# A change to a kernel

A Trainium2 kernel in raw Bass for eight cores. Each change is traced through the code before it is run; then its result is given, and at the end why.

## The inputs

From the reference program:

~~~python
kernel_name = 'mk_seq_preln_d2_jaxref_1024_0c33b2'
~~~

The reference program's inputs, by name, type and shape, before any split over the cores:

~~~text
L0_attn_x: float32 [8, 2048, 1024]
L0_attn_Wqkv: float32 [3072, 1024]
L0_attn_bqkv: float32 [3072]
L0_attn_Wo: float32 [1024, 1024]
L0_attn_bo: float32 [1024]
L0_ffn_W1: float32 [4096, 1024]
L0_ffn_b1: float32 [4096]
L0_ffn_W2: float32 [1024, 4096]
L0_ffn_b2: float32 [1024]
L1_attn_Wq: float32 [1024, 256]
L1_attn_Wk: float32 [1024, 256]
L1_attn_Wv: float32 [1024, 1024]
L1_attn_Wo: float32 [1024, 1024]
L1_ffn_w_gate: int32 [3072, 1024]
L1_ffn_w_up: int32 [3072, 1024]
L1_ffn_w_down: int32 [1024, 3072]
~~~

## The kernel

This version passes the check below. Parts that the changes do not touch are left out, as marked.

~~~python
import itertools
import math
from contextlib import ExitStack
import numpy as np
import concourse.bass as bass
import concourse.mybir as mybir
from concourse.bass_utils import run_bass_kernel_spmd
F32 = mybir.dt.float32
BF16 = mybir.dt.bfloat16
I32 = mybir.dt.int32
AF = mybir.ActivationFunctionType
AL = mybir.AluOpType
AX = mybir.AxisListType
D = 1024
NFC = 8
FF = 4096
# ... lines 17 to 30 left out
def host_prepare(inputs):
# ... lines 32 to 43 left out
    H["wo0"] = _tile_km(np.asarray(inputs["L0_attn_Wo"], f32).T)
# ... lines 45 to 62 left out
def build_program(T=2048):
    NT = T // 512
    NTT = T // 128
# ... lines 66 to 69 left out
    NKT = T // 128
# ... lines 71 to 74 left out
    NB = 8 * NT
    nc = bass.Bass("TRN2", target_bir_lowering=False)
    st = ExitStack()
    dram = {"x": nc.dram_tensor("x", [128, NFC * T], F32, kind="ExternalInput").ap()}
    for nm, shp, dt in [
        ("wq0", [8, 128, 1024], F32), ("wk0", [8, 128, 1024], F32), ("wv0", [128, 8 * 1024], F32),
        ("bq0", [128, 8], F32), ("bk0", [128, 8], F32), ("bv0", [128, 8], F32),
        ("wo0", [128, 8 * 1024], F32), ("bo0", [128, 8], F32),
# ... lines 83 to 88 left out
    ]:
        dram[nm] = nc.dram_tensor(nm, shp, dt, kind="ExternalInput").ap()
    dram["out"] = nc.dram_tensor("out", [128, NFC * T], F32, kind="ExternalOutput").ap()
    dram["w1b"] = nc.dram_tensor("w1b", [NFC, 128, FF], BF16, kind="Internal").ap()
    dram["w2b"] = nc.dram_tensor("w2b", [NK0, 128, D], BF16, kind="Internal").ap()
    dram["den"] = nc.dram_tensor("den", [NB, 1024], F32, kind="Internal").ap()
    dram["rden"] = nc.dram_tensor("rden", [NB, 1024], F32, kind="Internal").ap()
    def sem(name):
        return st.enter_context(nc.semaphore(name))
    def sbuf(name, shp, dt, stk=st):
        return stk.enter_context(nc.sbuf_tensor(name, shp, dt))
# ... lines 100 to 103 left out
    ONES_F = sbuf("ONES_F", [128, 128], F32)
    ONES_M = sbuf("ONES_M", [128, 128], BF16)
    BLK = sbuf("BLK", [128, 128], BF16)
    TRIL = sbuf("TRIL", [128, 128], BF16)
    IDN = sbuf("IDN", [128, 128], BF16)
    IOTA = sbuf("IOTA", [128, 128], F32)
    BQ = sbuf("BQ", [128, 8], F32)
    BQ8 = sbuf("BQ8", [128, 8], F32)
    BK = sbuf("BK", [128, 8], F32)
    BV = sbuf("BV", [128, 8], BF16)
    BO = sbuf("BO", [128, 8], F32)
    BO2 = sbuf("BO2", [128, 8], F32)
    B1 = sbuf("B1", [128, NK0], F32)
    B2 = sbuf("B2", [128, 8], F32)
# ... lines 118 to 124 stand in the diff
    RS1 = sbuf("RS1", [128, 1], F32)
    THRV = sbuf("THRV", [128, 2], F32)
    X = sbuf("X", [128, NFC * T], F32)
    place = [nc.sbuf_base - 4 * NFC * T]
    def at(name, cols, dt, off=None):
        o = place[0] if off is None else off
        t = nc.alloc_sbuf_tensor_at(name, [128, cols], dt, offset=o)
        if off is None:
            place[0] = o + cols * (2 if dt is BF16 else 4)
        return t
    V0 = at("V0", NTT * 8 * 192, BF16)
    QP = [at(f"QP{i}", T, BF16) for i in range(2)]
    KP = [at(f"KP{i}", T, BF16) for i in range(2)]
    assert place[0] == nc.sbuf_base
    o_y = place[0]
    Y = at("Y0", NFC * T, BF16)
# ... lines 141 to 148 stand in the diff
    WTB = [at(f"WTB{i}", 1024, BF16) for i in range(4)]
    QS = at("QS", T, BF16)
    KS = at("KS", T, BF16)
    WQP = [at(f"WQP{i}", 1024, BF16) for i in range(2)]
    WKP = [at(f"WKP{i}", 1024, BF16) for i in range(2)]
    o_wv = place[0]
    WV = [at(f"WV{i}", 8 * 512, BF16) for i in range(2)]
    WO0 = at("WO0", 8 * 1024, BF16, o_wv)
    XB = [at(f"XB{i}", NFC * 512, BF16, o_y + i * 2 * NFC * 512) for i in range(NT)]
    XSQ = [at(f"XSQ{i}", NFC * 512, BF16, o_w + i * 2 * NFC * 512) for i in range(2)]
    MB = [at(f"MB{i}", 512, BF16, o_p + i * 6144) for i in range(2)]
    RR = [at(f"RR{i}", 512, BF16, o_p + i * 6144 + 1024) for i in range(2)]
    UU = [at(f"UU{i}", 512, F32, o_p + i * 6144 + 2048) for i in range(2)]
    WW = [at(f"WW{i}", 512, F32, o_p + i * 6144 + 4096) for i in range(2)]
    v5 = V0.rearrange("p (t r g d) -> p t r g d", t=NTT, r=8, g=3)
    def xs(c, tc):
        return X[:, c * T + tc * 512: c * T + tc * 512 + 512]
# ... lines 166 to 169 left out
    d_x = [sem(f"d_x{i}") for i in range(NT)]
# ... lines 171 to 176 left out
    l_w = sem("l_w")
    l_r = sem("l_r")
    l_app = sem("l_app")
    ak_mm = sem("ak_mm")
    ak_ev = sem("ak_ev")
    av_mm = sem("av_mm")
    av_ev = sem("av_ev")
    n_sq = sem("n_sq")
    an_mm = sem("an_mm")
# ... lines 186 to 199 stand in the diff
    def load_v(e, hf):
        e.dma_start(WV[hf].rearrange("p (c f) -> p c f", f=512),
                    dram["wv0"].rearrange("p (c f) -> p c f", f=1024)[:, :, hf * 512:(hf + 1) * 512]
                    ).then_inc(d_wv[hf], 16)
    with ExitStack() as ps:
        PM = [psum(f"PM{i}", [128, 512], F32, ps) for i in range(2)]
        PE2 = [psum(f"PE2{i}", [128, 512], F32, ps) for i in range(2)]
        PKQ = psum("PKQ", [128, 1024], F32, ps)
        PV0 = psum("PV0", [128, 1024], F32, ps)
        def start_pool(e):
            xv = dram["x"].rearrange("p (c t) -> p c t", c=NFC)
            def load_x(tc):
                e.dma_start(XB[tc].rearrange("p (c t) -> p c t", c=NFC),
# ... lines 213 to 223 stand in the diff
                   allow_small_or_imprecise_dtypes=True)
            e.dma_start(BV[:, :], dram["bv0"]).then_inc(d_bv, 16)
        def start_sp(e):
            e.dma_start(BQ[:, :], dram["bq0"]).then_inc(d_b, 16)
            e.dma_start(BK[:, :], dram["bk0"]).then_inc(d_b, 16)
            e.dma_start(BO[:, :], dram["bo0"]).then_inc(d_b, 16)
            e.dma_start(B1[:, :], dram["b1"]).then_inc(d_b, 16)
            e.dma_start(B2[:, :], dram["b2"]).then_inc(d_b, 16)
        def start_pe(e):
            def stats(tc):
                e.wait_ge(d_x[tc], 16)
# ... lines 235 to 247 left out
            for tc in range(NT):
# ... lines 249 to 253 left out
                for w, WB in enumerate((WKP[0], WQP[0])):
                    if tc > 0:
                        e.wait_ge(ak_ev, 2 * tc - 1 + w)
                    for c in range(NFC):
                        i = e.matmul(PKQ[:, w * 512:(w + 1) * 512], WB[:, c * 128:(c + 1) * 128],
                                     x0s(c, tc * 512, 512), start=(c == 0), stop=(c == NFC - 1))
                    i.then_inc(ak_mm, 1)
                if tc == 0:
                    e.wait_ge(d_wv[0], 16)
                for tt in range(4 * tc, 4 * tc + 4):
                    if tt >= 2:
                        e.wait_ge(av_ev, tt - 1)
                    for c in range(NFC):
                        i = e.matmul(PV0[:, (tt % 2) * 512:(tt % 2) * 512 + 512],
                                     x0s(c, tt * 128, 128), WV[0][:, c * 512:(c + 1) * 512],
# ... lines 269 to 290 stand in the diff
                    e.wait_ge(av_mm, tt + 1)
                    e.activation(ev_v(tt, 0),
                                 PV0[:, (tt % 2) * 512:(tt % 2) * 512 + 512].rearrange(
                                     "p (r g d) -> p r g d", r=4, g=2),
                                 AF.Copy).then_inc(av_ev, 1)
            for tc in range(NT):
                b = tc % 2
                e.wait_ge(l_st, tc + 1)
                if tc >= 2:
                    e.wait_ge(l_app, tc - 1)
                e.activation(MB[b][:, :], PM[b][:, :], AF.Copy)
                e.activation(UU[b][:, :], PM[b][:, :], AF.Square).then_inc(l_u, 1)
                e.wait_ge(l_w, tc + 1)
                e.activation(WW[b][:, :], WW[b][:, :], AF.Ln, bias=CB[:, 0:1])
                e.drain()
                e.activation(RR[b][:, :], WW[b][:, :], AF.Exp, scale=-0.5).then_inc(l_r, 1)
                if tc > 0:
# ... lines 308 to 316 stand in the diff
            e.memset(ONES_M[:, :], 1.0 / 1024.0)
            e.memset(BLK[:, :], 0.0)
            e.drain()
            e.memset(BLK[0:64, 0:64], 1.0)
# ... lines 321 to 327 stand in the diff
                    e.wait_ge(l_st, tc - 1)
                e.tensor_mul(XSQ[tc % 2][:, :], XB[tc][:, :], XB[tc][:, :]).then_inc(l_sq, 1)
            def keys(tc):
                if tc == 0:
                    e.wait_ge(d_b, 16 * 5)
                    e.tensor_scalar_mul(BQ8[:, :], BQ[:, :], 0.125)
                    e.drain()
                e.wait_ge(ak_mm, 2 * tc + 1)
                ev_k(e, KP[0][:, tc * 512:(tc + 1) * 512], PKQ[:, 0:512], 0).then_inc(ak_ev, 1)
                e.wait_ge(ak_mm, 2 * tc + 2)
                ev_q(e, QP[0][:, tc * 512:(tc + 1) * 512], PKQ[:, 512:1024], 0).then_inc(ak_ev, 1)
            square(0)
            for tc in range(NT):
# ... lines 341 to 343 left out
                if tc + 1 < NT:
                    square(tc + 1)
                e.wait_ge(l_u, tc + 1)
                e.tensor_sub(WW[b][:, :], PE2[b][:, :], UU[b][:, :]).then_inc(l_w, 1)
                e.tensor_sub(xl, xb, MB[b][:, :].unsqueeze(1).broadcast_to([128, NFC, 512]))
                e.drain()
                e.wait_ge(l_r, tc + 1)
                e.tensor_mul(xl, xl, RR[b][:, :].unsqueeze(1).broadcast_to([128, NFC, 512])
                             ).then_inc(l_app, 1)
# ... lines 353 to 376 stand in the diff
            blk.tensor(start_pe)
            blk.scalar(start_act)
            blk.vector(start_dve)
    d_sl = [sem(f"d_sl{i}") for i in range(3)]
    d_st = [sem(f"d_st{i}") for i in range(4)]
    d_dn = sem("d_dn")
    d_dt = sem("d_dt")
    d_rs = sem("d_rs")
    d_rb = sem("d_rb")
    d_wo0 = sem("d_wo0")
    d_xr = [sem(f"d_xr{i}") for i in range(NT)]
    s_s = sem("s_s")
    s_exp = sem("s_exp")
    s_pv = sem("s_pv")
    af_mm = sem("af_mm")
    f_ev = sem("f_ev")
    po_ev = sem("po_ev")
    s_rc = sem("s_rc")
    s_nrm = sem("s_nrm")
    t_sum = sem("t_sum")
    t_tot = sem("t_tot")
    t_cmp = sem("t_cmp")
    o_mm = sem("o_mm")
    o_ev = sem("o_ev")
    NSTEP = NB * NKT
    FILL = []
    nv = 0
    for b in range(NB):
        pr, qc = divmod(b, NT)
# ... lines 406 to 424 stand in the diff
        S = psum("S", [128, 2048], F32, ps)
        G = [psum("G0", [128, 1024], F32, ps), psum("G1", [128, 1024], F32, ps)]
        w1q = dram["w1"].rearrange("c p (q f) -> c q p f", f=1024)
        w1bq = dram["w1b"].rearrange("c p (q f) -> c q p f", f=1024)
        def slab(w, s):
            return w1q[s // 4, s % 4] if w == 0 else dram["w2"][s]
        def slab_b(w, s):
            return w1bq[s // 4, s % 4] if w == 0 else dram["w2b"][s]
        def attn_pe(e):
            def scores(i):
                b, kt = divmod(i, NKT)
                pr, qc = divmod(b, NT)
# ... lines 437 to 443 stand in the diff
                                 QP[pr % 2][64 * aa:64 * aa + 64, qc * 512:(qc + 1) * 512],
                                 start=True, stop=True)
                m.then_inc(s_s, 1)
            def values(i):
                b, kt = divmod(i, NKT)
                pr = b // NT
                e.wait_ge(s_exp, i + 1)
                if kt == 0:
                    if b >= 2:
                        e.wait_ge(po_ev, b - 1)
                    if b >= 1:
                        e.wait_ge(f_ev, FBASE[b])
                for aa in range(2):
                    v0 = kt * 8 * 192 + pr * 192 + 64 * aa
                    m = e.matmul(G[b % 2][:, aa * 512:(aa + 1) * 512], V0[:, v0:v0 + 128],
                                 P[i % 4][:, aa * 512:(aa + 1) * 512],
                                 start=(kt == 0), stop=(kt == NKT - 1))
                m.then_inc(s_pv, 1)
            def fill(b):
                nx = b // NT + 1
                pool = G[(b + 1) % 2]
                if b > 0:
# ... lines 466 to 476 stand in the diff
                        WB = WKP[nx % 2] if kind == "K" else WQP[nx % 2]
                        if kind == "K" and a == 0:
                            e.wait_ge(d_wqk[nx % 2], 32 * (nx // 2 + 1))
                        for c in range(NFC):
                            m = e.matmul(px, WB[:, c * 128:(c + 1) * 128],
                                         x0s(c, a * 512, 512), start=(c == 0), stop=(c == NFC - 1))
                            if c < NFC - 1:
                                yield
                        m.then_inc(af_mm, 1)
                    elif kind == "V":
                        if a == 0:
                            e.wait_ge(d_wv[1], 16)
                        for c in range(NFC):
                            m = e.matmul(px, x0s(c, a * 128, 128), WV[1][:, c * 512:(c + 1) * 512],
                                         start=(c == 0), stop=(c == NFC - 1))
                            if c < NFC - 1:
                                yield
                        m.then_inc(af_mm, 1)
# ... lines 495 to 523 stand in the diff
                                    yield
                        m.then_inc(af_mm, 1)
                    yield
            scores(0)
            scores(1)
            for b in range(NB):
                pieces = fill(b) if FILL[b] else iter(())
                total = sum(SIZE[k] for k, _ in FILL[b])
                done = 0
                for kt in range(NKT):
                    i = b * NKT + kt
                    if i + 2 < NSTEP:
                        scores(i + 2)
                    values(i)
                    want = min(total, max(total * (kt - 2) // 12, kt - 2)) if kt < 14 else total
                    while done < want:
                        next(pieces)
                        done += 1
                for _ in pieces:
                    pass
            for g in range(NFC * NT):
                tc, fc = divmod(g, NFC)
                if fc == 0:
                    e.wait_ge(s_nrm, NB - NT + tc + 1)
                if g >= 4:
                    e.wait_ge(o_ev, g - 3)
                elif g == 0:
                    e.wait_ge(s_exp, NSTEP)
                for c in range(NFC):
                    m = e.matmul(S[:, (g % 4) * 512:(g % 4) * 512 + 512],
                                 WO0[:, c * 1024 + fc * 128: c * 1024 + fc * 128 + 128],
                                 Y[:, c * T + tc * 512: c * T + tc * 512 + 512],
                                 start=(c == 0), stop=(c == NFC - 1))
                m.then_inc(o_mm, 1)
        def attn_act(e):
            for i in range(NSTEP):
                b, kt = divmod(i, NKT)
                pr, qc = divmod(b, NT)
# ... lines 562 to 577 stand in the diff
                    for s in range(32):
                        n = w * 64 + s
                        e.wait_ge(d_sl[n % 3], 16 * (n // 3 + 1))
                        e.reduce_sum(RACC[:, s:s + 1], WSL[n % 3][:, :], axis=AX.X,
                                     apply_absolute_value=True).then_inc(t_sum, 1)
                        if s == 31:
                            e.drain()
                            e.reduce_sum(RS1[:, 0:1], RACC[:, 0:32], axis=AX.X)
                            e.drain().then_inc(t_tot, 1)
                        yield
                    for s in range(32):
                        n = w * 64 + 32 + s
                        m = w * 32 + s
                        e.wait_ge(d_sl[n % 3], 16 * (n // 3 + 1))
# ... lines 592 to 597 stand in the diff
                        e.drain().then_inc(t_cmp, 1)
                        yield
# ... lines 600 to 606 stand in the diff
            def normalize(b):
# ... lines 608 to 616 stand in the diff
                nx = b // NT + 1
                pool = G[(b + 1) % 2]
                px = pool[:, (j % 2) * 512:(j % 2) * 512 + 512]
                e.wait_ge(af_mm, FBASE[b] + j + 1)
                if kind == "K":
                    ev_k(e, KP[nx % 2][:, a * 512:(a + 1) * 512], px, nx).then_inc(f_ev, 1)
                    if a == NT - 1:
                        e.drain()
                        e.tensor_mul(KS[:, :], KP[nx % 2][:, :], KP[nx % 2][:, :]).then_inc(n_sq, 1)
                elif kind == "Q":
                    ev_q(e, QP[nx % 2][:, a * 512:(a + 1) * 512], px, nx).then_inc(f_ev, 1)
                    if a == NT - 1:
                        e.drain()
                        e.tensor_mul(QS[:, :], QP[nx % 2][:, :], QP[nx % 2][:, :]).then_inc(n_sq, 1)
                elif kind == "V":
# ... lines 632 to 652 stand in the diff
                    e.drain()
# ... lines 654 to 685 stand in the diff
                tc, fc = divmod(g, NFC)
                e.wait_ge(o_mm, g + 1)
                if fc == 0:
                    e.wait_ge(d_xr[tc], 16)
                e.scalar_tensor_tensor(xs(fc, tc), S[:, (g % 4) * 512:(g % 4) * 512 + 512],
                                       BO2[:, fc:fc + 1], xs(fc, tc), AL.add, AL.add
                                       ).then_inc(o_ev, 1)
        def attn_pool(e):
            e.tensor_single_scalar(TRIL[:, :], IOTA[:, :], 0.0, AL.is_ge)
            e.tensor_single_scalar(IDN[:, :], IOTA[:, :], 0.0, AL.is_equal)
            e.tensor_single_scalar(HMASK[:, :], IOTA16[:, :], 0.0, AL.is_le)
            e.tensor_single_scalar(IOTA16[:, :], IOTA16[:, :], -16.0, AL.is_gt)
            e.drain()
            e.tensor_mul(HMASK[:, :], HMASK[:, :], IOTA16[:, :])
            def load_slab(n):
                w, r = divmod(n, 64)
                e.dma_start(WSL[n % 3][:, :], slab(w, r % 32)).then_inc(d_sl[n % 3], 16)
            for n in range(3):
                load_slab(n)
            for n in range(128):
                if n % 16 == 0:
                    pr = n // 16
                    if 1 <= pr < 7:
                        e.wait_ge(af_mm, fills_of(pr))
                        load_pair(e, pr + 1)
                    if pr == 4:
                        e.dma_start(WO0[:, :], dram["wo0"]).then_inc(d_wo0, 16)
                w, r = divmod(n, 64)
                if r < 32:
                    e.wait_ge(t_sum, w * 32 + r + 1)
                else:
                    m = w * 32 + r - 32
                    e.wait_ge(t_cmp, m + 1)
# ... lines 719 to 735 stand in the diff
                e.dma_start(DT[:, :], dram["den"][b].rearrange("(p f) -> p f", f=8)
                            ).then_inc(d_dt, 16)
                e.wait_ge(s_rc, b + 1)
# ... lines 739 to 749 stand in the diff
            blk.scalar(attn_act)
            blk.vector(attn_dve)
            blk.gpsimd(attn_pool)
            blk.sync(attn_sp)
    ln_cast = sem("ln_cast")
    ln_sq = sem("ln_sq")
    ln_sA = sem("ln_sA")
    ln_sB = sem("ln_sB")
# ... lines 758 to 763 left out
    def ln_phase(XLN, which):
        k0 = which * NT
        with ExitStack() as ps:
# ... lines 767 to 772 left out
            RB = sbuf("lnRB" + sfx, [128, 512], BF16, ps)
# ... lines 774 to 802 left out
            def act(e):
                for tc in range(NT):
# ... lines 805 to 807 left out
                    for c in range(NFC):
                        i = e.activation(blk8(XB, c), xs(c, tc), AF.Copy)
                    i.then_inc(ln_cast, 1)
                    e.wait_ge(ln_mom, k + 1)
                    e.activation(lnwS, wS, AF.Ln, scale=2.0 ** -20, bias=CB[0:1, 0:1])
                    e.drain()
                    e.activation(rS, lnwS, AF.Exp, scale=-0.5).then_inc(ln_rs, 1)
                    e.wait_ge(ln_bc, k + 1)
                    e.activation(RB[:, :], psR[:, :], AF.Copy)
                    e.activation(MRB[:, :], psM[:, :], AF.Copy).then_inc(ln_bev, 1)
            def dve(e):
                for tc in range(NT):
# ... lines 820 to 828 left out
                    e.drain()
                    e.tensor_mul(uS, sS, sS)
                    e.drain()
# ... lines 832 to 836 left out
                    e.drain()
                    e.tensor_copy(RBF[:, 512:1024], mrS).then_inc(ln_row, 1)
                    e.wait_ge(ln_bev, k + 1)
                    for c in range(NFC):
                        e.tensor_mul(blk8(TMPA, c), blk8(XB, c), RB[:, :])
                    e.drain()
# ... lines 843 to 850 left out
    def proj_phase(which, W, bias, d_w, loads):
# ... lines 852 to 855 left out
        with ExitStack() as ps:
            PWO = psum(f"PWO{which}", [128, 1024], F32, ps)
            T1 = sbuf(f"T1{which}", [128, 1024], F32, ps)
            def pe(e):
                e.wait_ge(d_w, loads)
                for g in range(NG):
                    fc, tc = divmod(g, NT)
                    if g >= 2:
                        e.wait_ge(w_ev, g - 1)
                    for c in range(NFC):
                        i = e.matmul(PWO[:, (g % 2) * 512:(g % 2) * 512 + 512],
                                     W[:, c * 1024 + fc * 128: c * 1024 + fc * 128 + 128],
                                     Y[:, c * T + tc * 512: c * T + tc * 512 + 512],
                                     start=(c == 0), stop=(c == NFC - 1))
                    i.then_inc(w_mm, 1)
            def act(e):
                for g in range(NG):
                    fc, tc = divmod(g, NT)
# ... lines 874 to 878 left out
                    if bias is None:
                        e.activation(t1, pw, AF.Copy).then_inc(w_ev, 1)
                    else:
                        e.activation(t1, pw, AF.Identity, bias=bias[:, fc:fc + 1]).then_inc(w_ev, 1)
            def dve(e):
                for g in range(NG):
                    fc, tc = divmod(g, NT)
                    e.wait_ge(w_ev, g + 1)
                    e.tensor_add(xs(fc, tc), xs(fc, tc),
                                 T1[:, (g % 2) * 512:(g % 2) * 512 + 512]).then_inc(w_add, 1)
            def pool(e):
                if which == 0:
                    e.dma_start(W[:, :], dram["wo0"]).then_inc(d_w, 16)
# ... lines 892 to 907 left out
    with ExitStack() as ps:
# ... lines 909 to 913 left out
        w1v = dram["w1b"].rearrange("c p (b f) -> b c p f", f=512)
        w2v = dram["w2b"].rearrange("k p (b f) -> b k p f", f=128)
# ... lines 916 to 950 left out
        def ffn0_act(e):
            for tch in range(NTCH):
                for g in range(NG1):
                    fidx, col = divmod(g, NCOL)
# ... lines 955 to 967 left out
        def ffn0_dve(e):
            for tch in range(NTCH):
                for g in range(NG2):
                    dcc, col = divmod(g, NCOL)
# ... lines 972 to 1020 left out
    with ExitStack() as ps:
# ... lines 1022 to 1026 left out
        NQ = 4 * NT
        def qkv1_pe(e):
            e.wait_ge(d_qkv1, 48)
            for g in range(NQ):
                which, r = divmod(g, 2 * NT)
                fc, tc = divmod(r, NT)
# ... lines 1033 to 1035 left out
                for c in range(NFC):
                    i = e.matmul(PP1[:, (g % 2) * 512:(g % 2) * 512 + 512],
                                 WB[:, c * 256 + fc * 128: c * 256 + fc * 128 + 128],
# ... lines 1039 to 1041 left out
            e.wait_ge(q_ev, NQ)
            for g in range(2 * NTT):
                which, tt = divmod(g, NTT)
# ... lines 1045 to 1054 left out
            for g in range(2 * NTT):
                tt, half = divmod(g, 2)
# ... lines 1057 to 1064 left out
        def qkv1_act(e):
            for g in range(NQ):
                which, r = divmod(g, 2 * NT)
                fc, tc = divmod(r, NT)
                e.wait_ge(q_mm, g + 1)
                e.activation((QF, KF)[which][:, fc * T + tc * 512: fc * T + tc * 512 + 512],
                             PP1[:, (g % 2) * 512:(g % 2) * 512 + 512], AF.Copy).then_inc(q_ev, 1)
            for g in range(2 * NTT):
                which, tt = divmod(g, NTT)
                e.wait_ge(k_mm, g + 1)
                e.activation((QTK, KTK)[which][:, tt * 256:(tt + 1) * 256],
                             PP1[:, (g % 2) * 512:(g % 2) * 512 + 256], AF.Identity,
                             scale=(S1 if which == 0 else S1 / math.sqrt(2.0))).then_inc(k_ev, 1)
        def qkv1_dve(e):
            v4 = V1.rearrange("p (t h f) -> p t h f", t=NTT, h=16)
            e.memset(v4[:, :, :, 64:65], 1.0)
            e.drain().then_inc(v_ones, 1)
            for g in range(2 * NTT):
                tt, half = divmod(g, 2)
# ... lines 1084 to 1088 left out
        def qkv1_pool(e):
            e.dma_start(WQ1[:, :], dram["wq1"]).then_inc(d_qkv1, 16)
            e.dma_start(WK1[:, :], dram["wk1"]).then_inc(d_qkv1, 16)
            e.dma_start(WV1[:, :], dram["wv1"]).then_inc(d_qkv1, 16)
# ... lines 1093 to 1115 left out
    Y = sbuf("Y1", [128, NFC * T], BF16, es1y)
    WO1 = sbuf("WO1b", [128, 8 * 1024], BF16, es1y)
    with ExitStack() as ps:
        KFB = [[sbuf(f"KFB{i}_{j}", [128, 2 * 384], BF16, ps) for j in range(2)] for i in range(2)]
# ... lines 1120 to 1134 left out
        def unit(i):
            hp, r = divmod(i, 2 * NCH)
            ch, lane = divmod(r, 2)
# ... lines 1138 to 1204 left out
        def lin_act(e):
            def y_out(i):
# ... lines 1207 to 1210 left out
                e.activation(YT1[lane][:, :], PY[lane][0:64, :], AF.Copy).then_inc(u_yt, 1)
            for i in range(NU):
                h, ch, lane = unit(i)
                if i + 1 < NU and unit(i + 1)[1] > 0:
# ... lines 1215 to 1219 left out
                    e.activation(STSB[jl][:, :], PST[jl][:, :], AF.Copy).then_inc(u_sev, 1)
# ... lines 1221 to 1223 left out
                e.activation(ARAW[lane][:, :], PG[lane][:, :], AF.Square, scale=0.125,
                             bias=CB[:, 2:3]).then_inc(u_sq, 1)
                if i + 2 < NU and unit(i + 2)[1] > 0:
# ... lines 1227 to 1230 left out
                    e.activation(QFM[j % 3].rearrange("p (c t f) -> p t c f", c=3, t=2),
                                 PTR.rearrange("p (t c f) -> p t c f", t=2, c=3),
                                 AF.Copy).then_inc(u_qfm, 1)
# ... lines 1234 to 1236 left out
                e.activation(ZSC1[lane][64:65, :], PY[lane][64:65, :], AF.Ln)
                e.drain()
                e.activation(Z1[lane][64:65, :], ZSC1[lane][64:65, :], AF.Exp,
                             scale=-1.0).then_inc(u_z, 1)
# ... lines 1241 to 1243 left out
        def lin_dve(e):
# ... lines 1245 to 1252 left out
            e.drain().then_inc(u_init, 1)
            def build(i):
# ... lines 1255 to 1270 left out
                e.drain().then_inc(u_bld, 1)
# ... lines 1272 to 1284 left out
            def y_out(i):
# ... lines 1286 to 1288 left out
                y0 = (h // 2) * T + ch * 256
                e.tensor_mul(Y[64 * (h % 2): 64 * (h % 2) + 64, y0:y0 + 256],
# ... lines 1291 to 1311 left out
        def lin_pool(e):
            e.dma_start(WO1[:, :], dram["wo1"]).then_inc(d_wo1, 16)
# ... lines 1314 to 1333 left out
    with ExitStack() as ps:
# ... lines 1335 to 1382 left out
        def ffn1_act(e):
            for tch in range(NTCH):
                for gg in range(NG1):
# ... lines 1386 to 1389 left out
                    e.activation(SGT[:, :], PGU[:, (g % 2) * 512:(g % 2) * 512 + 512], AF.Sigmoid,
                                 scale=Q127).then_inc(g_sig, 1)
                for gg in range(NG2):
# ... lines 1393 to 1396 left out
                    e.activation(TF2[:, (n % 2) * 512:(n % 2) * 512 + 512],
                                 PDN[:, (n % 2) * 512:(n % 2) * 512 + 512], AF.Identity,
                                 scale=Q127 ** 3).then_inc(n_ev, 1)
        def ffn1_dve(e):
            for tch in range(NTCH):
                for gg in range(NG1):
                    g = NG1 * tch + gg
                    fidx, col = divmod(gg, NCOL)
# ... lines 1405 to 1407 left out
                    e.drain()
# ... lines 1409 to 1412 left out
                for gg in range(NG2):
                    n = NG2 * tch + gg
                    dcc, col = divmod(gg, NCOL)
# ... lines 1416 to 1418 left out
        def ffn1_pool(e):
            def load_gu(n):
                e.dma_start(WGS[n % 2].rearrange("p (c f) -> p c f", f=512),
                            dram["wg1"][n % NFB1].rearrange("c p f -> p c f")).then_inc(d_gu[n % 2], 16)
                e.dma_start(WUS[n % 2].rearrange("p (c f) -> p c f", f=512),
                            dram["wu1"][n % NFB1].rearrange("c p f -> p c f")).then_inc(d_gu[n % 2], 16)
            def load_d(n):
                e.dma_start(WDS[n % 2].rearrange("p (k f) -> p k f", f=128),
                            dram["wd1"][n % NFC].rearrange("k p f -> p k f")).then_inc(d_wd[n % 2], 16)
# ... lines 1428 to 1446 left out
    def out_sp(e):
        e.dma_start(dram["out"], X[:, :]).then_inc(d_out, 16)
# ... lines 1449 to 1455 left out
def kernel(**inputs):
    T = 2048
# ... lines 1458 to 1461 left out
    for c in range(8):
        m = dict(H)
        m["x"] = host_x_core(x[c], T)
        in_maps.append(m)
# ... lines 1466 to 1468 left out
~~~

## The check

Each version is built for the chip and then run in the instruction-level simulator with its race detector on. The run must end, and the outputs must be finite and agree with the reference within bounds. A version can fail by a data race, a semaphore race, a deadlock, NaN or inf, wrong values, a read of memory that it has not written, or a refusal by the build. The simulator fills memory that was never written with NaN and refuses most reads of bytes that still belong to an earlier tile. The race detector takes semaphore waits and drains, with what follows from them, as order. Queue order serves between TensorE's matmuls and transposes, except in the row-tile case below; on another engine it does not order a compute instruction's write after an earlier compute instruction's read, whatever the distance. It also counts as data races, when nothing orders them, two engines on one PSUM bank and 32-partition quadrant, reads included; two matmuls from different row tiles of one tiling mode into one bank and quadrant; and two Pool instructions in which different Q7 cores both read or both write the same 16 partitions, the cores being counted from each operand's start partition. A wait on an engine's compute instruction covers its earlier compute instructions. Most reads of SBUF or PSUM bytes last written under another tensor's name are refused, padding included.

## Change 1, to the kernel above

~~~diff
--- before.py
+++ after.py
@@ -118,7 +118,8 @@
     CB = sbuf("CB", [128, 3], F32)
     HMASK = sbuf("HMASK", [128, 8], F32)
     IOTA16 = sbuf("IOTA16", [128, 8], F32)
-    NRED = sbuf("NRED", [128, 8], F32)
+    NRED = sbuf("NRED", [128, 12], F32)
+    MX2 = sbuf("MX2", [128, 2], F32)
     NEGC = [sbuf(f"NEGC{i}", [128, 1], F32) for i in range(2)]
     DT = sbuf("DT", [128, 8], F32)
     RACC = sbuf("RACC", [128, 32], F32)
@@ -141,8 +142,8 @@
     XLN0 = at("XLN0", NFC * T, BF16)
     o_p = place[0]
     P = [at(f"P{i}", 1024, BF16) for i in range(4)]
-    TU = at("TU", 1024, F32)
-    RB = at("RB", 512, F32)
+    TU = [at(f"TU{i}", 1024, F32) for i in range(2)]
+    RB = [at(f"RB{i}", 512, F32) for i in range(2)]
     o_w = place[0]
     WSL = [at(f"WSL{i}", 1024, F32) for i in range(3)]
     TMP = at("TMP", 1024, BF16)
@@ -186,14 +187,20 @@
     an_ev = sem("an_ev")
     ag_mm = sem("ag_mm")
     g_mx = sem("g_mx")
-    g_ex = sem("g_ex")
-    g_neg = sem("g_neg")
     def ev_q(e, dst, px, pr):
         return e.tensor_scalar(dst, px, 0.125, BQ8[:, pr:pr + 1], AL.mult, AL.add)
     def ev_k(e, dst, px, pr):
         return e.tensor_scalar_add(dst, px, BK[:, pr:pr + 1])
     def ev_v(tt, hf):
         return v5[:, tt, 4 * hf:4 * hf + 4, 0:3:2, :]
+    def bound(e):
+        e.drain()
+        e.reduce_max(NRED[:, 8:9], NRED[:, 0:4], axis=AX.X)
+        e.reduce_max(NRED[:, 9:10], NRED[:, 4:8], axis=AX.X)
+        e.drain()
+        e.tensor_mul(MX2[0:1, 0:1], NRED[0:1, 8:9], NRED[0:1, 9:10])
+        e.tensor_mul(MX2[64:65, 1:2], NRED[64:65, 8:9], NRED[64:65, 9:10])
+        e.drain().then_inc(g_mx, 1)
     def load_pair(e, pr):
         e.dma_start(WKP[pr % 2][:, :], dram["wk0"][pr]).then_inc(d_wqk[pr % 2], 16)
         e.dma_start(WQP[pr % 2][:, :], dram["wq0"][pr]).then_inc(d_wqk[pr % 2], 16)
@@ -213,11 +220,15 @@
                             xv[:, :, tc * 512:(tc + 1) * 512]).then_inc(d_x[tc], 16)
             load_x(0)
             load_pair(e, 0)
+            e.wait_ge(d_x[0], 16)
+            load_x(1)
             load_v(e, 0)
-            for tc in range(1, NT):
-                load_x(tc)
+            e.wait_ge(d_x[1], 16)
+            load_x(2)
+            load_x(3)
+            e.wait_ge(d_x[3], 16)
+            load_pair(e, 1)
             load_v(e, 1)
-            load_pair(e, 1)
             e.iota(IOTA[:, :], [[1, 128]], channel_multiplier=-1,
                    allow_small_or_imprecise_dtypes=True)
             e.iota(IOTA16[:, :], [[16, 8]], channel_multiplier=-1,
@@ -269,22 +280,16 @@
                                      start=(c == 0), stop=(c == NFC - 1))
                     i.then_inc(av_mm, 1)
             e.wait_ge(ak_ev, 2 * NT)
-            for j in range(4):
-                if j % 2 == 0:
-                    e.wait_ge(n_sq, j // 2 + 1)
-                if j > 0:
-                    e.wait_ge(an_ev, j)
-                for h in range(2):
-                    i = e.matmul(PKQ[:, h * 512:(h + 1) * 512], BLK[:, :],
-                                 (KS, QS)[j // 2][:, (j % 2) * 1024 + h * 512:
-                                                  (j % 2) * 1024 + h * 512 + 512],
-                                 start=True, stop=True)
-                i.then_inc(an_mm, 1)
+            for j in range(8):
+                if j % 4 == 0:
+                    e.wait_ge(n_sq, j // 4 + 1)
+                if j >= 2:
+                    e.wait_ge(an_ev, j - 1)
+                e.matmul(PKQ[:, (j % 2) * 512:(j % 2) * 512 + 512], BLK[:, :],
+                         (KS, QS)[j // 4][:, (j % 4) * 512:(j % 4) * 512 + 512],
+                         start=True, stop=True).then_inc(an_mm, 1)
             e.wait_ge(g_mx, 1)
-            for h in range(2):
-                i = e.matmul(PKQ[:, 512 * h:512 * h + 1], ONES_F[64 * h:64 * h + 1, :],
-                             NRED[64 * h:64 * h + 1, 6:7], start=True, stop=True)
-            i.then_inc(ag_mm, 1)
+            e.matmul(PKQ[:, 0:2], ONES_F[:, :], MX2[:, :], start=True, stop=True).then_inc(ag_mm, 1)
         def start_act(e):
             def values(tc):
                 for tt in range(4 * tc, 4 * tc + 4):
@@ -308,9 +313,12 @@
                     values(tc - 1)
             values(NT - 1)
             e.wait_ge(g_mx, 2)
-            e.activation(NRED[:, 7:8], NRED[:, 7:8], AF.Ln)
+            e.activation(NRED[:, 10:11], NRED[:, 10:11], AF.Ln)
             e.drain()
-            e.activation(NEGC[0][:, :], NRED[:, 7:8], AF.Exp, scale=0.5).then_inc(g_ex, 1)
+            e.activation(NRED[:, 11:12], NRED[:, 10:11], AF.Exp, scale=0.5)
+            e.drain()
+            e.activation(NEGC[0][:, :], NRED[:, 11:12], AF.Copy, scale=-1.0)
+            e.drain()
         def start_dve(e):
             e.memset(ONES_B[:, :], 1.0)
             e.memset(ONES_F[:, :], 1.0)
@@ -321,7 +329,9 @@
             e.memset(BLK[64:128, 64:128], 1.0)
             e.memset(CB[:, 0:1], 1e-5)
             e.memset(CB[:, 2:3], 0.5)
+            e.memset(MX2[:, :], 0.0)
             e.drain().then_inc(c_one, 1)
+            e.memset(v5[:, :, :, 1, :], 1.0)
             def square(tc):
                 e.wait_ge(d_x[tc], 16)
                 if tc >= 2:
@@ -353,24 +363,17 @@
                 if tc > 0:
                     keys(tc - 1)
             keys(NT - 1)
-            e.memset(v5[:, :, :, 1, :], 1.0)
             e.drain()
             e.tensor_mul(KS[:, :], KP[0][:, :], KP[0][:, :]).then_inc(n_sq, 1)
             e.tensor_mul(QS[:, :], QP[0][:, :], QP[0][:, :]).then_inc(n_sq, 1)
-            for j in range(4):
+            for j in range(8):
                 e.wait_ge(an_mm, j + 1)
-                e.reduce_max(NRED[:, j:j + 1], PKQ[:, :], axis=AX.X).then_inc(an_ev, 1)
-            e.drain()
-            e.reduce_max(NRED[:, 4:5], NRED[:, 0:2], axis=AX.X)
-            e.reduce_max(NRED[:, 5:6], NRED[:, 2:4], axis=AX.X)
-            e.drain()
-            e.tensor_mul(NRED[:, 6:7], NRED[:, 4:5], NRED[:, 5:6])
+                e.reduce_max(NRED[:, j:j + 1], PKQ[:, (j % 2) * 512:(j % 2) * 512 + 512],
+                             axis=AX.X).then_inc(an_ev, 1)
+            bound(e)
+            e.wait_ge(ag_mm, 1)
+            e.reduce_max(NRED[:, 10:11], PKQ[:, 0:2], axis=AX.X)
             e.drain().then_inc(g_mx, 1)
-            e.wait_ge(ag_mm, 1)
-            e.reduce_max(NRED[:, 7:8], PKQ.rearrange("p (h f) -> p h f", h=2)[:, :, 0], axis=AX.X)
-            e.drain().then_inc(g_mx, 1)
-            e.wait_ge(g_ex, 1)
-            e.tensor_scalar_mul(NEGC[0][:, :], NEGC[0][:, :], -1.0).then_inc(g_neg, 1)
         with nc.Block() as blk:
             blk.gpsimd(start_pool)
             blk.sync(start_sp)
@@ -406,19 +409,19 @@
         row = []
         if pr < 7:
             row = [[("K", 0), ("K", 1), ("K", 2)], [("K", 3), ("Q", 0), ("Q", 1)],
-                   [("Q", 2), ("Q", 3), ("NK", 0), ("NK", 1)],
-                   [("NQ", 0), ("NQ", 1), ("GB", 0)]][qc]
+                   [("NK", 0), ("Q", 2), ("NK", 1), ("Q", 3), ("NK", 2), ("NK", 3)],
+                   [("NQ", 0), ("NQ", 1), ("NQ", 2), ("NQ", 3), ("GB", 0)]][qc]
         if b in (8, 24):
             row = [("T", b // 16)] + row
         if pr < 4:
-            for _ in range((0, 0, 1, 3)[qc]):
-                row = row + [("V", nv)]
+            for at_end in ((), (), (-1,), (2, 4, 7))[qc]:
+                row.insert(at_end if at_end > 0 else len(row), ("V", nv))
                 nv += 1
         if b == 28:
             row = [("B", 0)]
         FILL.append(row)
     FBASE = [sum(len(r) for r in FILL[:b]) for b in range(NB + 1)]
-    SIZE = {"K": 8, "Q": 8, "V": 8, "NK": 2, "NQ": 2, "GB": 2, "T": 1, "B": 64}
+    SIZE = {"K": 8, "Q": 8, "V": 8, "NK": 1, "NQ": 1, "GB": 1, "T": 1, "B": 64}
     def fills_of(pair):
         return FBASE[NT * pair]
     with ExitStack() as ps:
@@ -437,7 +440,7 @@
                 if i >= 2:
                     e.wait_ge(s_exp, i - 1)
                 if qc == 0 and kt == 0 and pr > 0:
-                    e.wait_ge(f_ev, FBASE[b - 2] + 2)
+                    e.wait_ge(f_ev, FBASE[b - 2] + 4)
                 for aa in range(2):
                     m = e.matmul(S[:, (i % 2) * 1024 + aa * 512: (i % 2) * 1024 + aa * 512 + 512],
                                  KP[pr % 2][64 * aa:64 * aa + 64, kt * 128:(kt + 1) * 128],
@@ -466,11 +469,7 @@
                     e.wait_ge(po_ev, b)
                 for j, (kind, a) in enumerate(FILL[b]):
                     n = FBASE[b] + j
-                    wide = kind in ("NK", "NQ", "GB", "T", "B")
-                    after = j > 0 and FILL[b][j - 1][0] in ("NK", "NQ", "GB", "T", "B")
-                    if j > 0 and (wide or after):
-                        e.wait_ge(f_ev, n)
-                    elif j > 1:
+                    if j > 1:
                         e.wait_ge(f_ev, n - 1)
                     px = pool[:, (j % 2) * 512:(j % 2) * 512 + 512]
                     if kind in ("K", "Q"):
@@ -495,29 +494,22 @@
                     elif kind in ("NK", "NQ"):
                         SRC = KS if kind == "NK" else QS
                         e.wait_ge(n_sq, 2 * nx + (1 if kind == "NK" else 2))
-                        e.matmul(pool[:, 0:512], BLK[:, :], SRC[:, a * 1024:a * 1024 + 512],
-                                 start=True, stop=True)
-                        yield
-                        e.matmul(pool[:, 512:1024], BLK[:, :],
-                                 SRC[:, a * 1024 + 512:a * 1024 + 1024],
+                        e.matmul(px, BLK[:, :], SRC[:, a * 512:(a + 1) * 512],
                                  start=True, stop=True).then_inc(af_mm, 1)
                     elif kind == "GB":
                         e.wait_ge(g_mx, 2 * nx + 1)
-                        e.matmul(pool[:, 0:1], ONES_F[0:1, :], NRED[0:1, 6:7],
-                                 start=True, stop=True)
-                        yield
-                        e.matmul(pool[:, 512:513], ONES_F[64:65, :], NRED[64:65, 6:7],
+                        e.matmul(px[:, 0:2], ONES_F[:, :], MX2[:, :],
                                  start=True, stop=True).then_inc(af_mm, 1)
                     elif kind == "T":
                         e.wait_ge(t_tot, a + 1)
-                        e.matmul(pool[:, 0:1], ONES_F[:, :], RS1[:, :],
+                        e.matmul(px[:, 0:1], ONES_F[:, :], RS1[:, :],
                                  start=True, stop=True).then_inc(af_mm, 1)
                     else:
                         e.wait_ge(d_wo0, 16)
                         e.wait_ge(d_bv, 16)
                         for fc in range(NFC):
                             for c in range(NFC):
-                                m = e.matmul(pool[:, fc:fc + 1],
+                                m = e.matmul(px[:, fc:fc + 1],
                                              WO0[:, c * 1024 + fc * 128: c * 1024 + fc * 128 + 128],
                                              BV[:, c:c + 1], start=(c == 0), stop=(c == NFC - 1))
                                 if fc + c < 2 * NFC - 2:
@@ -562,16 +554,16 @@
                 e.wait_ge(s_s, i + 1)
                 if i >= 4:
                     e.wait_ge(s_pv, i - 3)
-                if qc == 0 and kt == 0:
-                    e.wait_ge(g_neg, pr + 1)
                 e.activation(P[i % 4][:, :], S[:, (i % 2) * 1024:(i % 2) * 1024 + 1024], AF.Exp,
                              bias=NEGC[pr % 2][:, 0:1]).then_inc(s_exp, 1)
                 if qc == NT - 1 and kt == NKT - 4 and pr < 7:
                     e.wait_ge(g_mx, 2 * (pr + 2))
-                    e.activation(NRED[:, 7:8], NRED[:, 7:8], AF.Ln)
+                    e.activation(NRED[:, 10:11], NRED[:, 10:11], AF.Ln)
                     e.drain()
-                    e.activation(NEGC[(pr + 1) % 2][:, :], NRED[:, 7:8], AF.Exp,
-                                 scale=0.5).then_inc(g_ex, 1)
+                    e.activation(NRED[:, 11:12], NRED[:, 10:11], AF.Exp, scale=0.5)
+                    e.drain()
+                    e.activation(NEGC[(pr + 1) % 2][:, :], NRED[:, 11:12], AF.Copy, scale=-1.0)
+                    e.drain()
         def attn_dve(e):
             def ternary():
                 for w in range(2):
@@ -592,6 +584,7 @@
                         if m >= 4:
                             e.wait_ge(d_st[m % 4], 16 * (m // 4))
                         e.tensor_single_scalar(TMP[:, :], WSL[n % 3][:, :], THRV[:, 1:2], AL.is_lt)
+                        yield
                         e.drain()
                         e.scalar_tensor_tensor(WTB[m % 4][:, :], WSL[n % 3][:, :], THRV[:, 0:1],
                                                TMP[:, :], AL.is_gt, AL.subtract)
@@ -600,7 +593,7 @@
             tern = ternary()
             def take_out(b):
                 e.wait_ge(s_pv, (b + 1) * NKT)
-                e.tensor_copy(TU[:, :], G[b % 2][:, :]).then_inc(po_ev, 1)
+                e.tensor_copy(TU[b % 2][:, :], G[b % 2][:, :]).then_inc(po_ev, 1)
             def reciprocals(b):
                 e.wait_ge(d_dt, 16 * (b + 1))
                 e.reciprocal(DT[:, :], DT[:, :]).then_inc(s_rc, 1)
@@ -608,9 +601,9 @@
                 pr, qc = divmod(b, NT)
                 y0 = pr * T + qc * 512
                 e.wait_ge(d_rb, 32 * (b + 1))
-                e.tensor_mul(Y[0:64, y0:y0 + 512], TU[0:64, 0:512], RB[0:64, :])
-                e.tensor_mul(Y[64:128, y0:y0 + 512], TU[64:128, 512:1024],
-                             RB[64:128, :]).then_inc(s_nrm, 1)
+                e.tensor_mul(Y[0:64, y0:y0 + 512], TU[b % 2][0:64, 0:512], RB[b % 2][0:64, :])
+                e.tensor_mul(Y[64:128, y0:y0 + 512], TU[b % 2][64:128, 512:1024],
+                             RB[b % 2][64:128, :]).then_inc(s_nrm, 1)
                 e.drain()
             def take_fill(b, j):
                 kind, a = FILL[b][j]
@@ -632,21 +625,16 @@
                     e.tensor_copy(ev_v(a, 1), px.rearrange("p (r g d) -> p r g d", r=4, g=2)
                                   ).then_inc(f_ev, 1)
                 elif kind == "NK":
-                    e.reduce_max(NRED[:, a:a + 1], pool[:, :], axis=AX.X).then_inc(f_ev, 1)
+                    e.reduce_max(NRED[:, a:a + 1], px, axis=AX.X).then_inc(f_ev, 1)
                 elif kind == "NQ":
-                    e.reduce_max(NRED[:, 2 + a:3 + a], pool[:, :], axis=AX.X).then_inc(f_ev, 1)
-                    if a == 1:
-                        e.drain()
-                        e.reduce_max(NRED[:, 4:5], NRED[:, 0:2], axis=AX.X)
-                        e.reduce_max(NRED[:, 5:6], NRED[:, 2:4], axis=AX.X)
-                        e.drain()
-                        e.tensor_mul(NRED[:, 6:7], NRED[:, 4:5], NRED[:, 5:6])
-                        e.drain().then_inc(g_mx, 1)
+                    e.reduce_max(NRED[:, 4 + a:5 + a], px, axis=AX.X).then_inc(f_ev, 1)
+                    if a == 3:
+                        bound(e)
                 elif kind == "GB":
-                    e.reduce_max(NRED[:, 7:8], pool[:, 0:2], axis=AX.X).then_inc(f_ev, 1)
+                    e.reduce_max(NRED[:, 10:11], px[:, 0:2], axis=AX.X).then_inc(f_ev, 1)
                     e.drain().then_inc(g_mx, 1)
                 elif kind == "T":
-                    e.tensor_scalar(THRV[:, 0:1], pool[:, 0:1], 1.0 / (32 * 128.0 * 1024.0), 1e-8,
+                    e.tensor_scalar(THRV[:, 0:1], px[:, 0:1], 1.0 / (32 * 128.0 * 1024.0), 1e-8,
                                     AL.mult, AL.max).then_inc(f_ev, 1)
                     e.drain()
                     e.tensor_scalar_mul(THRV[:, 0:1], THRV[:, 0:1], 0.5)
@@ -654,32 +642,29 @@
                     e.tensor_scalar_mul(THRV[:, 1:2], THRV[:, 0:1], -1.0)
                     e.drain()
                 else:
-                    e.tensor_add(BO2[:, :], pool[:, 0:8], BO[:, :]).then_inc(f_ev, 1)
+                    e.tensor_add(BO2[:, :], px[:, 0:8], BO[:, :]).then_inc(f_ev, 1)
                     e.drain()
             for b in range(NB):
-                pr, qc = divmod(b, NT)
                 nf = len(FILL[b])
                 if b > 0:
                     take_out(b - 1)
-                pieces = 4
-                for j in range(max(nf, 2)):
+                pieces = 6
+                for j in range(max(nf, 3)):
                     if j < nf:
                         take_fill(b, j)
-                    if pieces > 0:
+                    if j == 0 and b > 1:
+                        normalize(b - 2)
+                    elif j == 1 and b > 0:
+                        reciprocals(b - 1)
+                    if pieces > 0 and (j < nf - 1 or nf < 3):
                         next(tern, None)
                         pieces -= 1
-                    if j == 1 and b > 0:
-                        reciprocals(b - 1)
-                while pieces > 0:
+                for _ in range(pieces):
                     next(tern, None)
-                    pieces -= 1
-                if b > 0:
-                    normalize(b - 1)
-                if qc == NT - 1 and pr < 7:
-                    e.wait_ge(g_ex, pr + 2)
-                    e.tensor_scalar_mul(NEGC[(pr + 1) % 2][:, :], NEGC[(pr + 1) % 2][:, :],
-                                        -1.0).then_inc(g_neg, 1)
+            for _ in tern:
+                pass
             take_out(NB - 1)
+            normalize(NB - 2)
             reciprocals(NB - 1)
             normalize(NB - 1)
             for g in range(NFC * NT):
@@ -719,17 +704,19 @@
                     e.dma_start(slab_b(w, m % 32), WTB[m % 4][:, :]).then_inc(d_st[m % 4], 16)
                 if n + 3 < 128:
                     load_slab(n + 3)
+            for tc in range(NT):
+                if tc == 0:
+                    e.wait_ge(s_pv, NSTEP)
+                elif tc == 1:
+                    e.wait_ge(d_rb, 32 * NB)
+                e.dma_start(X.rearrange("p (c t) -> p c t", c=NFC)[:, :, tc * 512:(tc + 1) * 512],
+                            dram["x"].rearrange("p (c t) -> p c t", c=NFC)[
+                                :, :, tc * 512:(tc + 1) * 512]).then_inc(d_xr[tc], 16)
         def attn_sp(e):
             for b in range(NB):
                 e.wait_ge(po_ev, b + 1)
-                e.dma_start(dram["den"][b:b + 1, 0:512], TU[64:65, 0:512]).then_inc(d_dn, 16)
-                e.dma_start(dram["den"][b:b + 1, 512:1024], TU[0:1, 512:1024]).then_inc(d_dn, 16)
-                if b == NB - 1:
-                    for tc in range(NT):
-                        e.dma_start(
-                            X.rearrange("p (c t) -> p c t", c=NFC)[:, :, tc * 512:(tc + 1) * 512],
-                            dram["x"].rearrange("p (c t) -> p c t", c=NFC)[
-                                :, :, tc * 512:(tc + 1) * 512]).then_inc(d_xr[tc], 16)
+                e.dma_start(dram["den"][b:b + 1, 0:512], TU[b % 2][64:65, 0:512]).then_inc(d_dn, 16)
+                e.dma_start(dram["den"][b:b + 1, 512:1024], TU[b % 2][0:1, 512:1024]).then_inc(d_dn, 16)
                 e.wait_ge(d_dn, 32 * (b + 1))
                 if b > 0:
                     e.wait_ge(s_rc, b)
@@ -739,11 +726,11 @@
                 e.dma_start(dram["rden"][b].rearrange("(p f) -> p f", f=8), DT[:, :]
                             ).then_inc(d_rs, 16)
                 e.wait_ge(d_rs, 16 * (b + 1))
-                if b > 0:
-                    e.wait_ge(s_nrm, b)
-                e.dma_start(RB[0:64, :], dram["rden"][b, 0:512].partition_broadcast(64)
+                if b > 1:
+                    e.wait_ge(s_nrm, b - 1)
+                e.dma_start(RB[b % 2][0:64, :], dram["rden"][b, 0:512].partition_broadcast(64)
                             ).then_inc(d_rb, 16)
-                e.dma_start(RB[64:128, :], dram["rden"][b, 512:1024].partition_broadcast(64)
+                e.dma_start(RB[b % 2][64:128, :], dram["rden"][b, 512:1024].partition_broadcast(64)
                             ).then_inc(d_rb, 16)
         with nc.Block() as blk:
             blk.tensor(attn_pe)
~~~

### Trace

Step 1. The diff in order.
- NRED grows to 12 columns; MX2 [128,2] F32 is new. TU and RB become pairs, so o_w moves up.
- Semaphores g_ex and g_neg go; `bound` is new and increments g_mx.
- start_pool throttles its x loads on d_x and moves `load_pair(e, 1)`.
- The start_pe norms become 8 matmuls over the PKQ halves, plus one MX2 matmul. start_act makes NEGC[0] itself. start_dve sets MX2 and the V0 ones earlier.
- FILL rows and SIZE change; the scores wait becomes +4; every fill now uses `px` and waits for `f_ev` n-1 when j > 1.
- attn_act negates on ACT. The compare step of `ternary` gains a `yield`. TU and RB alternate by b % 2.
- The DVE loop has `pieces = 6`, puts normalize(b-2) at j=0 and reciprocals(b-1) at j=1, and drains `tern` after the blocks.
- The X reload moves from attn_sp to attn_pool. RB DMAs wait for `s_nrm` b-1.

Step 2. Space. From sbuf_base: Y 32768, XLN0 32768, P 8192, TU 8192, RB 4096, WSL 12288, TMP 2048, WTB 8192, QS and KS 8192, WQP and WKP 8192, WV 16384. The sum is 141312. X adds 65536, giving 206848. The visible constants add about 2700 bytes, and ONES_B is left out. That is near 209800, under the about 208 KiB that the Trainium skill's SBUF page gives as usable. MB/RR/UU/WW end at o_p+12288, below o_w = o_p+20480, so XSQ stays clear of them.

Step 3. Is MX2 written everywhere before the K=128 matmul reads it? `e.memset(MX2[:, :], 0.0)` precedes a drain, `bound` writes [0,0] and [64,1], and its last drain increments g_mx, which PE awaits. Pair 1 overwrites MX2 only after start_dve's wait on ag_mm, and later pairs only after DVE has taken GB through af_mm. Closed.

Step 4. NEGC without g_neg. ACT writes NRED[10], NRED[11] and NEGC with a drain after each, and its own exps follow the last drain. The write of NEGC[(pr+1)%2] comes after two drains past older exps. Ordered.

Step 5. TU and RB pairs. take_out(b-1) overwrites TU of b-3; normalize(b-3) ran in block b-1 behind its `d_rb` wait, which follows SP's wait on d_dn. SP's RB DMA for b waits for `s_nrm` b-1, so normalize(b-2) is done. Could the d_rb increments of b+1 meet the wait for b? They need `s_rc` b+2 from reciprocals(b+1) in block b+3, after normalize(b) in block b+2. No.

Step 6. FILL for pair 0. Block 0 holds 3 fills and block 1 holds 3. Block 2 holds NK0, Q2, NK1, Q3, NK2, NK3, V: 7. Block 3 starts as NQ0, NQ1, NQ2, NQ3, GB, and inserts at 2, 4, 7 give NQ0, NQ1, V, NQ2, V, NQ3, GB, V: 8. So FBASE[3] = 13 and FBASE[4] = 21. The scores wait of FBASE[b-2]+4 covers Q3 at index 3, which is right. ACT's g_mx wait after exp kt=12 needs GB issued by PE's trip kt=12. GB is piece 1+1+8+1+8+1+1 = 21 of 29, and want there is 29*10//12 = 24. That much is in time on PE.

Step 7. How fast does DVE now consume slabs, and can Pool supply them? Every block calls `next(tern, None)` six times, against four before. The first 32 calls each wait for slab n = call-1 through `e.wait_ge(d_sl[n % 3], 16 * (n // 3 + 1))`. Blocks 0, 1 and 2 make calls 1 to 18, slabs 0 to 17.
Block 3: at j=0, take_fill(3,0), normalize(1), call 19, slab 18. Pool issues slab 18 at the end of its iteration n=15, after t_sum reaches 16. That is fine.
At j=1: take_fill(3,1), reciprocals(2), and since 1 < nf-1 = 7, call 20, which waits for slab 19 on d_sl[1] at 112.
Slab 19 is issued by `load_slab(n + 3)` in Pool iteration n=16. That iteration begins with n % 16 == 0, pr = 1, and `e.wait_ge(af_mm, fills_of(1))`, which is af_mm >= FBASE[4] = 21, all fills of block 3 included.

Step 8. Can PE reach af_mm 21 while DVE stands at call 20? DVE has done take_fill for j=0 and j=1 of block 3, so f_ev is 15. PE fill j waits for `f_ev` n-1 with n = 13+j: j=2 needs 14, j=3 needs 15, j=4 needs 16. PE stops at j=4 with af_mm at 17. Pool waits for 21, DVE for slab 19, PE for f_ev 16. Each waits for the next, and no other increment exists for those values. ACT stops as well, since it needs g_mx from GB. In the old pace of four calls, slab 19 fell in block 4, after all of block 3's fills, so the cycle is new. No timing avoids it: the calls per block are fixed in Python.

Step 9. Later places. The `if b in (8, 24)` row still places T in block 8, but with six calls the 33rd, the first compare reading `THRV[:, 1:2]`, falls in block 5. No printed line writes THRV before T. That would be a read of unwritten memory, behind the stop in block 3. Likewise w=1 compares would begin in block 21, before the T of block 24.

Step 10. X reload on Pool. `s_pv` at NSTEP covers the matmul reads of V0, QP and KP, since PE is in order and has itself waited on f_ev and n_sq. The DVE adds wait for d_xr. It is ordered, though never reached.

Step 11. Weighing. The cycle Pool (af_mm 21), PE (f_ev 16), DVE (slab 19) in block 3 is certain on every schedule and comes before the early THRV read in block 5. No race or refusal was found ahead of it. The forecast is a deadlock in the attention block.

Verdict before the run: it deadlocks (chance of passing: 3 in 100).

### Result

The version deadlocked.

~~~text
DeadlockException: Deadlock detected!
simulate(): machine quiescent with 5 timeline(s) still parked — deadlock:
  Core 0: DVE waits for PL, PL waits for PE, PE waits for DVE.
  Core 0: DVE is stuck at I-6608 (EventSemaphore, just before kernel.py:573): d_sl1 (Sem128) is 96 and must be >= 112. PL I-7772 (DMACopy, kernel.py:687) would add 16, but comes 4 instructions after I-7768, where PL is stuck; 36 more instructions would add to it.
  Core 0: PL is stuck at I-7768 (EventSemaphore, just before kernel.py:205): af_mm (Sem146) is 17 and must be >= 21. PE I-1094 (Matmult, kernel.py:489) would add 1, but comes 26 instructions after I-1068, where PE is stuck; 120 more instructions would add to it.
  Core 0: PE is stuck at I-1068 (EventSemaphore, just before kernel.py:489): f_ev (Sem147) is 15 and must be >= 16. DVE I-6611 (TensorCopy, kernel.py:625) would add 1, but comes 3 instructions after I-6608, where DVE is stuck; 122 more instructions would add to it.
  Core 0: ACT is stuck at I-5103 (EventSemaphore, just before kernel.py:557): s_s (Sem143) is 58 and must be >= 59. PE I-1072 (Matmult, kernel.py:445) would add 1, but comes 4 instructions after I-1068, where PE is stuck; 453 more instructions would add to it.
  Core 0: SP is stuck at I-8113 (EventSemaphore, just before kernel.py:718): po_ev (Sem148) is 3 and must be >= 4. DVE I-6639 (TensorCopy, kernel.py:596) would add 1, but comes 31 instructions after I-6608, where DVE is stuck; 28 more instructions would add to it.
~~~

## Trying a fix

Steps 7 and 8 found it: DVE's missing d_sl1 112 is slab 19, Pool's af_mm 21 is FBASE[4], and PE's f_ev 16 guards fill 4 of block 3. Pairs 3, 4, 6 and 7 wait too far ahead likewise. Step 9's late T needs moving to blocks 5 and 21.

~~~diff
--- before.py
+++ after.py
@@ -412,6 +412,6 @@
                    [("NK", 0), ("Q", 2), ("NK", 1), ("Q", 3), ("NK", 2), ("NK", 3)],
                    [("NQ", 0), ("NQ", 1), ("NQ", 2), ("NQ", 3), ("GB", 0)]][qc]
-        if b in (8, 24):
-            row = [("T", b // 16)] + row
+        if b in (5, 21):
+            row.insert(2, ("T", b // 16))
         if pr < 4:
             for at_end in ((), (), (-1,), (2, 4, 7))[qc]:
@@ -692,7 +692,8 @@
                     pr = n // 16
                     if 1 <= pr < 7:
-                        e.wait_ge(af_mm, fills_of(pr))
+                        e.wait_ge(af_mm, max(fills_of(pr - 1), 1))
                         load_pair(e, pr + 1)
                     if pr == 4:
+                        e.wait_ge(af_mm, fills_of(4))
                         e.dma_start(WO0[:, :], dram["wo0"]).then_inc(d_wo0, 16)
                 w, r = divmod(n, 64)
~~~

Pair pr+1 overwrites weights last used before fills_of(pr-1), so the shorter wait suffices; WO0 keeps fills_of(4), first felt at slab 67 in block 16. Calls 32 and 128 end the sums at j=1 of blocks 5 and 21, T is taken at j=2, and calls 33 and 129 follow. Each pair load precedes its block. The remaining risk is a fault in the second half or the X reload, which the deadlock hid. Chance of passing: 85 in 100.

The patched version passed the check.

The run confirms that the patched version gets past block 3 and ends with right values; it was not run on a chip. The shorter waits cure the cycle, keeping six steps per block and `fills_of(4)` before WO0. Moving T cures the early THRV read; no run tested either hunk alone. Given up is slack: PE may wait in block 5 or 21 for `t_tot`, raised one DVE fill earlier. The printed lines show no further place to mend.

## Why change 1 failed

Every wait in the ring needs an increment that sits behind another wait of the ring. That rule comes from code and message: these are real semaphores on in-order streams. The Trainium skill's page on debugging hangs names unsatisfiable waits as a cause, so a chip would hang too (not run). Before the change, `pieces = 4` protected the Pool test: slab 19 was then wanted in block 4, after all of block 3's fills.

The trace in hindsight. Steps 7 and 8 decided it.

Step 8 is false in "ACT stops as well, since it needs g_mx from GB": ACT stands at `s_s` 58, needing 59, in trip kt = 10 of block 3, before the `g_mx` wait at kt = 12.

Step 5 is false in "from reciprocals(b+1) in block b+3": it is block b+2, at j = 1, still after `normalize(b)` at j = 0, so its conclusion stands.

Step 9's early THRV read (call 33 in block 5, T in block 8) is sound by the code, but no run reached it. The patched version takes T at j = 2 of block 5, between calls 32 and 33, and likewise in block 21 between calls 128 and 129.

The space sum did not stop the build. ONES_B rested on left-out lines.

To carry over. When a consumer's steps per block change, recount every producer wait tied to a fixed slab index (here `n % 16`) and every value written at a fixed block (here T), for the first block where the new pace runs ahead.
